# A change to a kernel

A Trainium2 kernel in raw Bass. Each change is traced through the code before it is run; then its result is given, and at the end why.

## The inputs

From the reference program:

~~~python
kernel_name = 'mk_gnn_preln_d2_gnn_r16_192b42'
~~~

The reference program's inputs, by name, type and shape:

~~~text
x: float32 [3125, 256]
src: int32 [100000]
dst: int32 [100000]
edge_attr_64: float32 [100000, 64]
edge_type_16: int32 [100000]
L0_gnn_W1: float32 [320, 256]
L0_gnn_b1: float32 [256]
L0_gnn_W2: float32 [256, 256]
L0_gnn_b2: float32 [256]
L0_gnn_Wg: float32 [320, 256]
L0_gnn_bg: float32 [256]
L0_gnn_gamma: float32 [256]
L0_gnn_beta: float32 [256]
L1_gnn_Wf: float32 [16, 256, 256]
L1_gnn_Wb: float32 [16, 256, 256]
L1_gnn_loop_weight: float32 [256, 256]
L1_gnn_forward_bias: float32 [256]
L1_gnn_backward_bias: float32 [256]
L1_gnn_self_bias: float32 [256]
~~~

## The kernel

This version passes the check below. Parts that the changes do not touch are left out, as marked.

~~~python
import concourse.bass as bass
from concourse import mybir
from contextlib import ExitStack
F32 = mybir.dt.float32
F32R = mybir.dt.float32r
I32 = mybir.dt.int32
ALU = mybir.AluOpType
ACT = mybir.ActivationFunctionType
AX = mybir.AxisListType
RMAX = bass.bass_isa.ReduceOp.max
P = 128
NODES, H, DE, RELS = 3125, 256, 64, 16
EDGES = 100000
NB = -(-NODES // P)
NPAD = NB * P
LAST = NODES - (NB - 1) * P
J = 4
SE = J * P
ST = -(-EDGES // SE)
COLS = ST * J
HK = H // P
AW = H + 2
NQ = RELS
EPS = 1e-5
NW = 15
OB = 6
SI = COLS // 8
S1 = 12
T1 = 2 * SI + NQ // 2 + 1
S2 = SI // 4 + 1
T2 = T1 + 2 * SI + 4
RG = 4
RI = P // RG
RR = COLS // RG
RP = ST // RG
GS = 4
QS = 24
assert ST == GS + QS * NQ // 2 and QS % GS == 0 and QS == NB - 1
assert ST % 2 == 0 and NQ % 2 == 0 and NB % 5 == 0 and (NB - 1) % OB == 0
assert ST % GS == 0 and COLS % RG == 0 and ST % RG == 0 and SI == S1 * (NQ // 2) + 2 == 2 * (S2 + QS)
def gnn_program(nc, x, dst_l, src_l, typ_l, ea_t, W1, b1, W2, b2, Wg, bg, gamma, beta,
                Wrel, Wl, fbias, bbias, sbias, out):
    ptab = nc.dram_tensor("ptab", (NPAD, 2 * H), F32, kind="Internal").ap()
    proj = [nc.dram_tensor(f"proj{d}", (RELS * NPAD, H), F32, kind="Internal").ap() for d in range(2)]
    sorted1 = nc.dram_tensor("sorted1", (P, COLS), F32, kind="Internal").ap()
    sorted2 = nc.dram_tensor("sorted2", (P, COLS), F32, kind="Internal").ap()
    ctx = ExitStack()
    with ctx:
        def sb(name, shape, dt=F32):
            return ctx.enter_context(nc.sbuf_tensor(name, shape, dt))
        def pb(name, shape):
            return ctx.enter_context(nc.psum_tensor(name, shape, F32))
        def sem(name):
            return ctx.enter_context(nc.semaphore(name))
# ... lines 55 to 78 left out
        dst_f = sb("dst_f", [P, COLS])
        src_f = sb("src_f", [P, COLS])
        row_src = sb("row_src", [P, COLS], I32)
# ... lines 82 to 84 left out
        row_dst = sb("row_dst", [P, COLS], I32)
# ... lines 86 to 88 left out
        gslot = sb("gslot", [P, GS, J], I32)
# ... lines 90 to 116 left out
        hT = hr[:, 0:12800].rearrange("p (c k n) -> p c k n", c=2, k=HK)
        wsp = hr[:, 12800:16896].rearrange("p (a c k f) -> p a c k f", a=2, c=2, k=HK)
        slot_iota, slot_base = srt[:, 0:P].bitcast(I32), srt[:, P:P + NB].bitcast(I32)
        onehot2 = [t.rearrange("p (a j n) -> p a j n", j=J, n=P) for t in (fa[:, 8192:8192 + GS * SE], fa[:, 4224:4224 + 3 * SE])]
        PARTS = ((1, 0), (0, 1), (0, 0))
# ... lines 122 to 125 left out
        pslots = [pu[:, 0, :], pu[:, 1, :], pg[:, 0:2, :].rearrange("p j f -> p (j f)"),
                  pg[:, 2:4, :].rearrange("p j f -> p (j f)"), pc[:, 0:2, :].rearrange("p j f -> p (j f)")]
# ... lines 128 to 151 left out
        s_wlo = sem("s_wlo")
# ... lines 153 to 165 left out
        s_in1 = sem("s_in1")
        s_out2 = sem("s_out2")
        s_plan = sem("s_plan")
        s_rows = sem("s_rows")
        s_gath = [[sem(f"s_gath{k}_{h}") for h in range(GS if k else 2)] for k in range(3)]
        s_back = sem("s_back")
        s_ea = [sem(f"s_ea{k}") for k in range(2)]
# ... lines 173 to 187 left out
        s_sagg = sem("s_sagg")
        s_sadd = sem("s_sadd")
        s_done = [None] + [sem(f"s_done{k}") for k in (1, 2)]
        s_rows2 = sem("s_rows2")
        s_xagg = [sem(f"s_xagg{k}") for k in range(3)]
        s_self = sem("s_self")
        s_selfadd = sem("s_selfadd")
# ... lines 195 to 197 left out
        s_pev = [sem(f"s_pev{k}") for k in range(5)]
        s_pst = [sem(f"s_pst{k}") for k in range(5)]
# ... lines 200 to 203 left out
        block = ctx.enter_context(nc.Block())
        def past(s, n):
            return not isinstance(s, int) or s >= n
        def evacuate(eng, copy, q, b):
            n = b % 5
            eng.wait_ge(s_proj, NB * q + b + 1)
            if b >= 5:
                eng.wait_ge(s_pst[n], 16 * (5 * q + b // 5))
            elif past(q, 1):
                eng.wait_ge(s_pst[n], 16 * 5 * q)
            copy(pstage[n].rearrange("p r f -> p (r f)"), pslots[n]).then_inc(s_pev[n], 1)
        def supertiles(eng):
            yield 0, 0, 0
            yield 1, 1, 0
            with eng.Fori(0, ST // 2 - 1) as i:
                yield 2 * i + 2, 0, i + 1
                yield 2 * i + 3, 1, i + 1
        def windows_of(eng, k, s, n):
            _, words = nc.values_load_multi_w_load_instructions(
                win[k][0:1, bass.ds(s, n)], engines=(eng.engine,), min_val=0, max_val=(1 << 24) - 1,
                skip_runtime_bounds_check_because="the program packs them")
            return [(bounded(eng, w & 31), bounded(eng, (w >> 5) & 31), (w >> 10) & 0x3FFF) for w in words]
        def bounded(eng, v):
            return eng.snap(nc.s_assert_within(v, 0, NB - 1, skip_runtime_bounds_check_because="they are blocks' numbers"))
        def quads(eng):
            for n in range(GS):
                yield n, n, 0
            with eng.Fori(1, ST // GS) as i:
                for n in range(GS):
                    yield GS * i + n, n, i
        @block.sync
        def _(sp):
            for t, a in ((dst_i, dst_l), (src_t, src_l), (typ_i, typ_l)):
                sp.dma_start(t[:, :], a).then_inc(s_idx, 16)
# ... lines 238 to 256 left out
            for s, par, pair in supertiles(sp):
                if past(s, 2):
                    sp.wait_ge(s_eal, s - 1)
                for h in range(2):
                    sp.dma_start(ea[h * DE:(h + 1) * DE, par, :],
                                 ea_t[bass.ds(s, 1), :, :].rearrange("o d e -> (o d) e")).then_inc(s_ea[par], 16)
            wv = Wrel.rearrange("(q r) (k p) f -> q p k r f", r=2, p=P)
            pv = [proj[d].rearrange("(q r b p) f -> q p b r f", r=2, b=NB, p=P) for d in range(2)]
            def load_weights(q, par):
                for kk in range(HK):
                    sp.dma_start(wraw[:, par, kk, :, :],
                                 wv[bass.ds(q, 1), :, kk, :, :].rearrange("q p r f -> (q p) r f")).then_inc(s_wrel[par], 16)
            def store_projections(q, d):
                for b in range(NB):
                    n = b % 5
                    sp.wait_ge(s_pev[n], 5 * q + b // 5 + 1)
                    sp.dma_start(pv[d][bass.ds(q - d * (NQ // 2), 1), :, b, :, :].rearrange("q p r f -> (q p) r f"),
                                 pstage[n]).then_inc(s_pst[n], 16)
            def relations(i, d, last=False):
                for u in range(2):
                    q = 2 * i + u
                    store_projections(q, d)
                    if not last:
                        sp.wait_ge(s_wlo, q + 1)
                        load_weights(q + 2, u)
            sp.wait_ge(s_core, ST)
# ... lines 283 to 291 left out
            for g in range(RG):
                sp.dma_start(key[g * RI:(g + 1) * RI, :].rearrange("i (k r) -> i k r", r=RR),
                             sorted1.rearrange("(k i) (g r) -> g i k r", i=RI, r=RR)[g]).then_inc(s_in1, 16)
            with sp.Fori(NQ // 4, NQ // 4 + 2) as i:
                relations(i, 1)
            sp.wait_ge(s_sort, T2)
            sp.dma_start(sorted2, srt[:, :]).then_inc(s_out2, 16)
            sp.wait_ge(s_out2, 16)
# ... lines 300 to 304 left out
                relations(i, 1)
            relations(NQ // 2 - 1, 1, last=True)
            for n in range(5):
                sp.wait_ge(s_pst[n], 16 * 5 * NQ)
            for b in range(0, NB - 1, OB):
                sp.wait_ge(s_final, b + OB)
                sp.dma_start(out[b * P:(b + OB) * P, :].rearrange("(b p) f -> p b f", p=P), res[:, b:b + OB, :]).then_inc(s_out, 16)
# ... lines 312 to 315 left out
        def _(pool):
            nc.gpsimd.iota(slot_iota, pattern=[[1, P]], base=0, channel_multiplier=0)
            nc.gpsimd.iota(slot_base, pattern=[[P, NB]], base=0, channel_multiplier=0)
            nc.gpsimd.memset(ident[:, :], 0.0)
            nc.gpsimd.memset(ones_row[:, :], 1.0).then_inc(s_pool, 1)
            pool.wait_ge(s_pool, 1)
            nc.gpsimd.affine_select(out=ident[:, :], in_=ident[:, :], compare_op=ALU.not_equal, fill=1.0,
                                    base=0, pattern=[[-1, P]], channel_multiplier=1).then_inc(s_memset, 1)
            def reduce_windows(k):
                pool.wait_ge(s_wmm[k], 1)
                nc.gpsimd.partition_all_reduce(wall[k].rearrange("p a s -> p (a s)"),
                                               wred.rearrange("p a s -> p (a s)"), P, RMAX).then_inc(s_wall[k], 1)
            for k in range(3):
                for c, more in ((s_xoh[k], 0), (s_xagg[k], 0), (s_xadd[k], 1)):
                    pool.sem_inc(c, NB + more)
            reduce_windows(0)
            for k in range(2):
                pool.wait_ge(s_tabst[k], 16 * ((NB + 1 - k) // 2))
            pool.wait_ge(s_ready, 1)
            for s, n, rnd in quads(pool):
                if past(s, 2):
                    pool.wait_ge(s_u, s - 1)
                    pool.wait_ge(s_gsum, s - 1)
                pool.wait_ge(s_plan, GS // 2 * rnd + n // 2 + 1)
                pool.sem_inc(s_go, 1)
                for j in range(J):
                    pool.indirect_dma_start(pbuf[:, n % 2, j, :], None, ptab[:, :],
                                            bass.IndirectOffsetOnAxis(ap=slot[:, n, j:j + 1], axis=0)
                                            ).then_inc(s_gath[0][n % 2], 16)
            pool.wait_ge(s_zero[0], 1)
            for k in (1, 2):
                if k == 2:
                    reduce_windows(1)
                for n in range(5):
                    pool.wait_ge(s_pst[n], 16 * 5 * (NQ // 2) * k)
                for s, n, rnd in quads(pool):
                    if past(s, GS):
                        pool.wait_ge(s_done[k], s - GS + 1)
                    elif k == 2:
                        pool.wait_ge(s_done[1], ST)
                    pool.wait_ge(s_rows if k == 1 else s_rows2, GS // 2 * rnd + n // 2 + 1)
                    pool.sem_inc(s_go, 1)
                    for j in range(J):
                        pool.indirect_dma_start(gbuf[:, n, j, 0:H], None, proj[k - 1][:, :],
                                                bass.IndirectOffsetOnAxis(ap=gslot[:, n, j:j + 1], axis=0)
                                                ).then_inc(s_gath[k][n], 16)
        @block.scalar
        def _(act):
            def sqrt_var(k):
                act.wait_ge(s_var[k], 1)
                nc.scalar.activation(rstd[:, :], mv[:, :, 1], ACT.Sqrt, bias=eps_t[:, 0:1]).then_inc(s_std[k], 1)
            def normalise(k, b, src, func):
                if b == 0:
                    act.wait_ge(s_norm[k], 1)
                nc.scalar.activation(acc[:, b, 0:H], src[:, b, 0:H], func, bias=nmr[:, b:b + 1],
                                     scale=rstd[:, b:b + 1]).then_inc(s_h[k], 1)
# ... lines 372 to 379 left out
            def features_high(s, par, pair):
                act.wait_ge(s_ea[par], 32 * (pair + 1))
                if past(s, 2):
                    act.wait_ge(s_u, s - 1)
                    act.wait_ge(s_g, s - 1)
                nc.scalar.copy(eas[:, par, :], ea[:, par, :]).then_inc(s_eah, 1)
            def relu_high(s, par):
                act.wait_ge(s_u, s + 1)
                if past(s, 2):
                    act.wait_ge(s_core, s - 1)
                for k in range(HK):
                    last = nc.scalar.activation(uT[:, par, 0, k, :], pu[:, k, :], ACT.Relu)
                last.then_inc(s_relu, 1)
            def gates(s, par):
                act.wait_ge(s_gsum, s + 1)
                nc.scalar.activation(gate[:, par, :, :], gate[:, par, :, :], ACT.Sigmoid).then_inc(s_gate, 1)
            def messages_high(s, par):
                act.wait_ge(s_msg, s + 1)
                if past(s, 2):
                    act.wait_ge(s_add[0], s - 1)
                nc.scalar.copy(msg[:, par, 0, :, :], gate[:, par, :, :]).then_inc(s_mhi, 1)
            def take_plan(s, n):
                nc.scalar.copy(slot[:, n:n + 2, :].rearrange("p a c -> p (a c)"),
                               src_t[:, bass.ds(J * s, 2 * J)]).then_inc(s_plan, 1)
# ... lines 404 to 427 left out
            def transposed_high(b):
                act.wait_ge(s_tr[1], b + 1)
                nc.scalar.copy(hT[:, 0, :, b * P:(b + 1) * P],
                               pa[:, b % 2, 0:H].rearrange("p (k n) -> p k n", k=HK)).then_inc(s_hhi, 1)
            for b in range(NB):
                normalise(2, b, res, ACT.Relu)
                if b >= 1:
                    transposed_high(b - 1)
            transposed_high(NB - 1)
            def relations(i, next_i, every=False):
                for u in range(2):
                    if next_i is True or u == 0:
                        weights_high(2 * i + u + 1, 1 - u, i + u)
                    for b in range(NB):
                        if every or b % 5 % 2 == 0:
                            evacuate(act, nc.scalar.copy, 2 * i + u, b)
            def weights_high(q, par, half):
                act.wait_ge(s_wrel[par], 16 * HK * (half + 1))
                if past(q, 2):
                    act.wait_ge(s_proj, NB * (q - 1))
                nc.scalar.copy(wsp[:, par, 0, :, :].rearrange("p k f -> p (k f)"),
                               wraw[:, par, :, :, :].rearrange("p k r f -> p (k r f)")).then_inc(s_whi, 1)
            weights_high(0, 0, 0)
            relations(0, True, every=True)
            with act.Fori(1, NQ // 4) as i:
                relations(i, True, every=True)
            with act.Fori(NQ // 4, NQ // 2 - 1) as i:
                relations(i, True)
            relations(NQ // 2 - 1, False)
            def take_rows2(s, n, rnd):
                for h in (n, n + 1):
                    if past(rnd, 1):
                        act.wait_ge(s_gath[2][h], 16 * J * rnd)
                    else:
                        act.wait_ge(s_gath[1][h], 16 * J * (ST // GS))
                nc.scalar.copy(gslot[:, n:n + 2, :].rearrange("p a j -> p (a j)"),
                               row_dst[:, bass.ds(J * s, 2 * J)]).then_inc(s_rows2, 1)
            act.wait_ge(s_wmm[1], 1)
            for n in range(0, GS, 2):
                take_rows2(n, n, 0)
            for b in range(NB):
                act.wait_ge(s_mean, b + 1)
                nc.scalar.copy(acc[:, b, :], iota[:, 0:1].to_broadcast([P, AW])).then_inc(s_zero[1], 1)
            with act.Fori(1, ST // GS) as i:
                for n in range(0, GS, 2):
                    take_rows2(GS * i + n, n, i)
        @block.tensor
        def _(pe):
            def transposes(k, b):
                pe.wait_ge(s_h[2 * k], b + 1)
                if b >= 2:
                    pe.wait_ge(s_hT[k], b - 1)
                for kk in range(HK):
                    last = nc.tensor.transpose(pa[:, b % 2, kk * P:(kk + 1) * P], acc[:, b, kk * P:(kk + 1) * P], ident[:, :])
                last.then_inc(s_tr[k], 1)
            def table(b):
                pe.wait_ge(s_hT[0], b + 1)
                if b >= 2:
                    pe.wait_ge(s_tabc, b - 1)
                for kk in range(HK):
                    nc.tensor.matmul(pu[:, b % 2, :], hTt[:, b % 2, kk, :], wtop[:, kk, :], start=(kk == 0), stop=False)
                nc.tensor.matmul(pu[:, b % 2, :], ones_row[:, :], brow[:, :], start=False, stop=True).then_inc(s_tab, 1)
            def own(b):
                pe.wait_ge(s_hT[1], b + 1)
                if b >= 2:
                    pe.wait_ge(s_selfadd, b - 1)
                for n, (a, c) in enumerate(PARTS):
                    for kk in range(HK):
                        last = nc.tensor.matmul(pu[:, b % 2, 0:H], hT[:, a, kk, b * P:(b + 1) * P], w2s[:, c, kk, :],
                                                start=(n == kk == 0), stop=(n == 2 and kk == HK - 1))
                last.then_inc(s_self, 1)
# ... lines 499 to 562 left out
            def sum_messages(s, par, w):
                sum_edges(0, s, par, [msg[:, par, c, :, :] for c in (1, 0)], (s_mlo, s + 1), H, w)
            def sum_messages_further(par, w):
                sum_further(0, par, [msg[:, par, c, :, :] for c in (1, 0)], H, w)
            def sum_projections(k, s, n, rnd, w):
                sum_edges(k, s, n % 2, [gbuf[:, n, :, :]], (s_gath[k][n], 16 * J * (rnd + 1)), AW, w)
                sum_further(k, n % 2, [gbuf[:, n, :, :]], AW, w)
            def sum_backward(s, n, rnd, w):
                lo, hi, wx = w
                def products2(out, at):
                    for j in range(J):
                        last = nc.tensor.matmul(out[:, 0:AW], onehot2[at // GS][:, at % GS, j, :], gbuf[:, n, j, :],
                                                start=(j == 0), stop=(j == J - 1))
                    return last
# ... lines 577 to 614 left out
                    transposes(1, b + 1)
                own(b)
            pe.wait_ge(s_selfadd, NB)
            def project(q, u, b, d):
                n = b % 5
                if b >= 5 or past(q, 1):
                    pe.wait_ge(s_pev[n], 5 * q + b // 5)
                if d:
                    nc.tensor.matmul(pslots[n].rearrange("p (r f) -> p r f", r=2), ones_k[:, :],
                                     bias_k[:, 1:2, :].to_broadcast([P, 2, H]), start=True, stop=False)
                for m, (a, c) in enumerate(PARTS):
                    for kk in range(HK):
                        last = nc.tensor.matmul(pslots[n], hT[:, a, kk, b * P:(b + 1) * P], wsp[:, u, c, kk, :],
                                                start=(not d and m == 0 and kk == 0), stop=(m == 2 and kk == HK - 1))
                last.then_inc(s_proj, 1)
            def forward_relations(i):
                for u in range(2):
                    pe.wait_ge(s_wlo, 2 * i + u + 1)
                    for b in range(NB):
                        project(2 * i + u, u, b, 0)
            forward_relations(0)
            with pe.Fori(1, NQ // 4) as i:
                forward_relations(i)
            for n, w in enumerate(windows_of(pe, 0, 0, GS)):
                sum_projections(1, n, n, 0, w)
            with pe.Fori(0, NQ // 4) as i:
                for u in range(2):
                    q = 2 * i + NQ // 2 + u
                    pe.wait_ge(s_wlo, q + 1)
                    project(q, u, 0, 1)
                    for m in range(QS):
                        project(q, u, m + 1, 1)
                        t = QS * u + m
                        if m % GS == 0:
                            w = windows_of(pe, 0, 2 * QS * i + GS + t, GS)
                        sum_projections(1, 2 * QS * i + GS + t, m % GS, 2 * QS // GS * i + 1 + t // GS, w[m % GS])
            pe.wait_ge(s_add[1], ST)
            pe.wait_ge(s_win[1], 1)
            for s, n, rnd in quads(pe):
# ... lines 654 to 657 left out
        def _(dve):
            n_link = [0]
            def link(ins):
                n_link[0] += 1
                ins.then_inc(s_dve, 1)
                dve.wait_ge(s_dve, n_link[0])
# ... lines 664 to 685 left out
            def add_own(b):
                dve.wait_ge(s_self, b + 1)
                last = nc.vector.scalar_tensor_tensor(out=res[:, b, :], in0=pu[:, b % 2, 0:H], scalar=2.0,
                                                      in1=res[:, b, :], op0=ALU.mult, op1=ALU.add)
                last.then_inc(s_selfadd, 1)
            def window_extremes(k, blk):
                v = blk.rearrange("p (s j) -> p s j", j=J)
                nc.vector.tensor_reduce(wred[:, 0, :], v, AX.X, ALU.max)
                link(nc.vector.tensor_reduce(wred[:, 1, :], v, AX.X, ALU.min))
                nc.vector.tensor_scalar(wred[:, 1, :], wred[:, 1, :], -1.0, None, ALU.mult).then_inc(s_wmm[k], 1)
# ... lines 696 to 731 left out
            def split(parts, raw):
                link(nc.vector.tensor_copy(parts[0], raw))
                nc.vector.tensor_tensor(parts[1], raw, parts[0], ALU.subtract)
            def split_row(parts, raw):
                link(nc.vector.tensor_copy(parts, raw))
                link(nc.vector.tensor_tensor(raw, raw, parts, ALU.subtract))
                link(nc.vector.tensor_scalar(parts, parts, ident[0:2, 0:1], None, ALU.mult))
                link(nc.vector.scalar_tensor_tensor(out=parts, in0=raw, scalar=ident[0:2, 1:2], in1=parts,
                                                    op0=ALU.mult, op1=ALU.add))
# ... lines 741 to 753 left out
            def add_gathered(s, par, pair):
                dve.wait_ge(s_g, s + 1)
                dve.wait_ge(s_gath[0][par], 16 * J * (pair + 1))
                if past(s, 2):
                    dve.wait_ge(s_mlo, s - 1)
                nc.vector.tensor_tensor(gate[:, par, :, :], pg[:, :, :], pbuf[:, par, :, H:2 * H], ALU.add).then_inc(s_gsum, 1)
            def features_low(s, par):
                dve.wait_ge(s_eah, s + 1)
                low = slice(DE, 2 * DE)
                nc.vector.tensor_tensor(eas[low, par, :], ea[low, par, :], eas[low, par, :], ALU.subtract).then_inc(s_eal, 1)
            def relu_low(s, par):
                dve.wait_ge(s_relu, s + 1)
                nc.vector.scalar_tensor_tensor(out=uT[:, par, 1, :, :], in0=pu[:, :, :], scalar=0.0, in1=uT[:, par, 0, :, :],
                                               op0=ALU.max, op1=ALU.subtract).then_inc(s_ulo, 1)
            def one_hot(k, s, par, keys, w):
                lo, hi, wx = w
                if past(s, 2):
                    dve.wait_ge(s_agg[k], s - 1)
                compare(k, par, lo, s, keys).then_inc(s_oh[k], 1)
            def compare(k, at, b, s, keys):
                nodes = (iota_p if k else iota[:, :]).unsqueeze(1).to_broadcast([P, J, P])
                own_keys = keys[:, bass.ds(J * s, J)].unsqueeze(2).to_broadcast([P, J, P])
                return nc.vector.scalar_tensor_tensor(out=(onehot0, onehot, onehot2[at // GS])[k][:, at % GS, :, :], in0=nodes, scalar=base[:, bass.ds(b, 1)],
                                                      in1=own_keys, op0=ALU.add, op1=ALU.is_equal)
            def messages(s, par):
                dve.wait_ge(s_core, s + 1)
                dve.wait_ge(s_gate, s + 1)
                nc.vector.tensor_tensor(gate[:, par, :, :], gate[:, par, :, :], pc[:, :, :], ALU.mult).then_inc(s_msg, 1)
            def messages_low(s, par):
                dve.wait_ge(s_mhi, s + 1)
                if past(s, 2):
                    dve.wait_ge(s_add[0], s - 1)
                nc.vector.tensor_tensor(msg[:, par, 1, :, :], gate[:, par, :, :], msg[:, par, 0, :, :],
                                        ALU.subtract).then_inc(s_mlo, 1)
            def add_sums(k, s, par, keys, width, w):
                lo, hi, wx = w
                def add_block(b):
                    dve.wait_ge(s_add[k], s + 1)
                    dve.wait_ge(s_xadd[k], wx + b)
                    dve.wait_ge(s_xagg[k], wx + b)
                    t = acc[:, bass.ds(b, 1), 0:width].rearrange("p o f -> p (o f)")
                    nc.vector.tensor_tensor(t, t, pa[:, 1 - par, 0:width], ALU.add).then_inc(s_xadd[k], 1)
                with dve.If(hi > lo):
                    compare(k, 2, bounded(dve, lo + 1), s, keys).then_inc(s_xoh[k], 1)
                dve.wait_ge(s_xadd[k], wx + lo + 1)
                if past(s, 1):
                    dve.wait_ge(s_add[k], s)
                dve.wait_ge(s_agg[k], s + 1)
                t = acc[:, bass.ds(lo, 1), 0:width].rearrange("p o f -> p (o f)")
                nc.vector.tensor_tensor(t, t, pa[:, par, 0:width], ALU.add).then_inc(s_add[k], 1)
                with dve.If(hi > lo):
                    with dve.If(hi > lo + 1):
                        with dve.Fori(lo + 2, hi + 1) as b:
                            add_block(b - 1)
                            compare(k, 2, b, s, keys).then_inc(s_xoh[k], 1)
                    add_block(hi)
                dve.sem_inc(s_done[k], 1)
            def compare2(s, n, w):
                lo, hi, wx = w
                if past(s, GS):
                    dve.wait_ge(s_agg[2], s - GS + 1)
                compare(2, n, lo, s, src_f).then_inc(s_oh[2], 1)
                if past(s, 2):
                    dve.wait_ge(s_sagg, s - 1)
                compare(2, GS + n % 2, bounded(dve, lo + 1), s, src_f).then_inc(s_soh, 1)
            def add2(s, n, w):
                lo, hi, wx = w
                def add(b, sums):
                    t = acc[:, bass.ds(b, 1), :].rearrange("p o f -> p (o f)")
                    return nc.vector.tensor_tensor(t, t, sums[:, 0:AW], ALU.add)
                dve.wait_ge(s_xadd[2], wx + lo + 2)
                if past(s, 1):
                    dve.wait_ge(s_sadd, s)
                dve.wait_ge(s_agg[2], s + 1)
                add(lo, first_sums[n]).then_inc(s_add[2], 1)
                dve.wait_ge(s_add[2], s + 1)
                dve.wait_ge(s_sagg, s + 1)
                add(bounded(dve, lo + 1), second_sums[n % 2]).then_inc(s_sadd, 1)
                with dve.If(hi > lo + 1):
                    with dve.Fori(lo + 2, hi + 1) as b:
                        dve.wait_ge(s_xadd[2], wx + b)
                        compare(2, GS + 2, b, s, src_f).then_inc(s_xoh[2], 1)
                        dve.wait_ge(s_sadd, s + 1)
                        dve.wait_ge(s_xagg[2], wx + b)
                        add(b, further_sums).then_inc(s_xadd[2], 1)
                dve.sem_inc(s_done[2], 1)
# ... lines 840 to 851 left out
                def add_block(b):
                    dve.wait_ge(s_add[0], s + 1)
                    dve.wait_ge(s_xadd[0], wx + b)
                    dve.wait_ge(s_xagg[0], wx + b)
                    t = acc[:, bass.ds(b, 1), 0:H].rearrange("p o f -> p (o f)")
                    nc.vector.tensor_tensor(t, t, pa[:, 1 - par, 0:H], ALU.add).then_inc(s_xadd[0], 1)
# ... lines 858 to 924 left out
            def weights_low(q, par):
                dve.wait_ge(s_whi, q + 1)
                nc.vector.tensor_tensor(wsp[:, par, 1, :, :].rearrange("p k f -> p (k f)"),
                                        wraw[:, par, :, :, :].rearrange("p k r f -> p (k r f)"),
                                        wsp[:, par, 0, :, :].rearrange("p k f -> p (k f)"), ALU.subtract).then_inc(s_wlo, 1)
            def sort_step(before, c):
                if not isinstance(before, int) or before > 0:
                    dve.wait_ge(s_sort, before)
                    dve.sem_inc(s_step, 1)
                top = tops[:, 8 * c:8 * c + 8]
                nc.vector.max(out=top, in_=key[:, :]).then_inc(s_sort, 1)
                dve.wait_ge(s_sort, before + 1)
                dve.sem_inc(s_step, 1)
                nc.vector.match_replace(out=key[:, :], in_to_replace=top, in_values=key[:, :], imm_value=0.0).then_inc(s_sort, 1)
            def keep_sorted(before, it, n):
                if not isinstance(it, int):
                    it = dve.snap(nc.s_assert_within(it, 0, SI - n, skip_runtime_bounds_check_because="the callers see to it"))
                dve.wait_ge(s_sort, before)
                nc.vector.tensor_copy(srt[:, bass.ds(8 * it, 8 * n)], tops[:, 0:8 * n]).then_inc(s_sort, 1)
            def forward_relations(i):
                for u in range(2):
                    weights_low(2 * i + u + 1, 1 - u)
                    before = (2 * S1 + 1) * (2 * i + u)
                    for n in range(S1):
                        sort_step(before + 2 * n, n)
                    keep_sorted(before + 2 * S1, S1 * (2 * i + u), S1)
            def sort_rest():
                rest = SI - S1 * (NQ // 2)
                before = T1 - 2 * rest - 1
                for n in range(rest):
                    sort_step(before + 2 * n, n)
                keep_sorted(before + 2 * rest, SI - rest, rest)
            def sort_region(i, u, half):
                before = T1 + (SI + 2) * i + (2 * S2 + 1) * u
                steps = S2 - u
                if u == half == 0:
                    dve.wait_ge(s_in1, 16 * RG)
                for c in range(2 * half, steps if half == QS // 2 - 1 else 2 * half + 2):
                    sort_step(before + 2 * c, c)
                if half == QS // 2 - 1:
                    keep_sorted(before + 2 * steps, SI // 2 * i + S2 * u, steps)
            weights_low(0, 0)
            forward_relations(0)
            with dve.Fori(1, NQ // 4) as i:
                forward_relations(i)
            sort_rest()
            def take_rows(k, s, n):
                table = row_src[:, :] if k == 1 else row_dst[:, :]
                if not isinstance(s, int):
                    s = dve.snap(nc.s_assert_within(s, 0, ST - 2, skip_runtime_bounds_check_because="an If sees to the last"))
                nc.vector.tensor_copy(gslot[:, n:n + 2, :].rearrange("p a j -> p (a j)"),
                                      table[:, bass.ds(J * s, 2 * J)]).then_inc(s_rows, 1)
            def order_by_source():
                dve.wait_ge(s_back, 16 * RG * (P // RI))
                key_i, blk_i = key[:, :].bitcast(I32), src_blk.bitcast(I32)
                link(nc.vector.tensor_scalar(row_dst[:, :], key_i, 16, 4095, ALU.logical_shift_right, ALU.bitwise_and))
                link(nc.vector.tensor_copy(src_f[:, :], row_dst[:, :]))
                link(nc.vector.tensor_scalar(blk_i, key_i, 23, 31, ALU.logical_shift_right, ALU.bitwise_and))
                link(nc.vector.tensor_copy(src_blk, blk_i))
                link(nc.vector.tensor_scalar(row_dst[:, :], key_i, 65535, None, ALU.bitwise_and))
                window_extremes(1, src_blk)
# ... lines 986 to 993 left out
                for b in range(NB):
                    nc.vector.scalar_tensor_tensor(out=res[:, b, :], in0=acc[:, b, 0:H], scalar=inv[:, b:b + 1],
                                                   in1=res[:, b, :], op0=ALU.mult, op1=ALU.add).then_inc(done, 1)
            take_rows(1, 0, 0)
            take_rows(1, 2, 2)
            w = windows_of(dve, 0, 0, GS)
            one_hot(1, 0, 0, dst_f, w[0])
            for n in range(1, GS):
                one_hot(1, n, n % 2, dst_f, w[n])
                add_sums(1, n - 1, 1 - n % 2, dst_f, AW, w[n - 1])
                if n == 2:
                    take_rows(1, GS, 0)
            with dve.Fori(0, NQ // 4) as i:
                with dve.If(i > NQ // 4 - 2):
                    order_by_source()
                for u in range(2):
                    q = 2 * i + NQ // 2 + u
                    for m in range(QS):
                        s = 2 * QS * i + GS + QS * u + m
                        if m % GS == 0:
                            w = windows_of(dve, 0, s - 1, GS + 1)
                        if m % 2 == 1:
                            with dve.If(i < 2):
                                sort_region(i, u, m // 2)
                        one_hot(1, s, m % 2, dst_f, w[m % GS + 1])
                        add_sums(1, s - 1, 1 - m % 2, dst_f, AW, w[m % GS])
                        if m % 2 == 0 and not (u == 1 and m == QS - 2):
                            take_rows(1, s + 2, (m + 2) % GS)
                        elif m % 2 == 0:
                            with dve.If(i < NQ // 4 - 1):
                                take_rows(1, s + 2, (m + 2) % GS)
                        if (m + 1) % 5 % 2 == 1:
                            evacuate(dve, nc.vector.tensor_copy, q, m + 1)
                        if m == 1 and u == 0:
                            weights_low(q + 1, 1)
                        elif m == 1:
                            with dve.If(i < NQ // 4 - 1):
                                weights_low(q + 1, 0)
            w = windows_of(dve, 0, ST - 1, 1)[0]
            add_sums(1, ST - 1, 1, dst_f, AW, w)
            dve.wait_ge(s_xadd[1], w[2] + w[1] + 1)
# ... lines 1035 to 1039 left out
            dve.wait_ge(s_zero[1], NB)
            def backward_quad(i, last=False):
                w = windows_of(dve, 1, GS * i, GS + (0 if last else 2))
                for n in range(GS):
                    if n + 2 < len(w):
                        compare2(GS * i + n + 2, (n + 2) % GS, w[n + 2])
                    add2(GS * i + n, n, w[n])
                return w
            for n in range(5):
                dve.wait_ge(s_pst[n], 16 * 5 * NQ)
            for n, w in enumerate(windows_of(dve, 1, 0, 2)):
                compare2(n, n, w)
            backward_quad(0)
            with dve.Fori(1, ST // GS - 1) as i:
                backward_quad(i)
            w = backward_quad(ST // GS - 1, last=True)[-1]
            dve.wait_ge(s_xadd[2], w[2] + w[1] + 1)
            dve.wait_ge(s_sadd, ST)
            mean(2, s_final)
_INS = ['x', 'dst_l', 'src_l', 'typ_l', 'ea_t', 'W1', 'b1', 'W2', 'b2', 'Wg', 'bg', 'gamma', 'beta',
        'Wrel', 'Wl', 'fbias', 'bbias', 'sbias']
def kernel(**inputs):
# ... lines 1062 to 1064 left out
    def order(a, fill):
        a = np.asarray(a)
        full = np.full((ST * SE,) + a.shape[1:], fill, a.dtype)
        full[:EDGES] = a
        return full.reshape((ST, P, J) + a.shape[1:])
# ... lines 1070 to 1083 left out
    for name in _INS:
        a = np.ascontiguousarray(named[name])
        arrays["in_" + name] = a
        args.append(nc.dram_tensor("in_" + name, a.shape, mybir.dt.from_np(a.dtype), kind="ExternalInput").ap())
    args.append(nc.dram_tensor("out_0", (NODES, H), F32, kind="ExternalOutput").ap())
# ... lines 1089 to 1092 left out
~~~

## The check

Each version is built for the chip and then run in the instruction-level simulator with its race detector on. The run must end, and the outputs must be finite and agree with the reference within bounds. A version can fail by a data race, a semaphore race, a deadlock, NaN or inf, wrong values, a read of memory that it has not written, or a refusal by the build. The simulator fills memory that was never written with NaN and refuses most reads of bytes that still belong to an earlier tile.

## Change 1, to the kernel above

~~~diff
--- before.py
+++ after.py
@@ -28,13 +28,14 @@
 S1 = 12
 T1 = 2 * SI + NQ // 2 + 1
 S2 = SI // 4 + 1
-T2 = T1 + 2 * SI + 4
 RG = 4
 RI = P // RG
 RR = COLS // RG
 RP = ST // RG
 GS = 4
 QS = 24
+QQ = QS // GS
+T2 = T1 + (2 * GS + 1) * QQ * (NQ // 4) + 5
 assert ST == GS + QS * NQ // 2 and QS % GS == 0 and QS == NB - 1
 assert ST % 2 == 0 and NQ % 2 == 0 and NB % 5 == 0 and (NB - 1) % OB == 0
 assert ST % GS == 0 and COLS % RG == 0 and ST % RG == 0 and SI == S1 * (NQ // 2) + 2 == 2 * (S2 + QS)
@@ -166,7 +167,7 @@
         s_in1 = sem("s_in1")
         s_out2 = sem("s_out2")
         s_plan = sem("s_plan")
-        s_rows = sem("s_rows")
+        s_rows = [None] + [sem(f"s_rows{k}") for k in (1, 2)]
         s_gath = [[sem(f"s_gath{k}_{h}") for h in range(GS if k else 2)] for k in range(3)]
         s_back = sem("s_back")
         s_ea = [sem(f"s_ea{k}") for k in range(2)]
@@ -188,7 +189,6 @@
         s_sagg = sem("s_sagg")
         s_sadd = sem("s_sadd")
         s_done = [None] + [sem(f"s_done{k}") for k in (1, 2)]
-        s_rows2 = sem("s_rows2")
         s_xagg = [sem(f"s_xagg{k}") for k in range(3)]
         s_self = sem("s_self")
         s_selfadd = sem("s_selfadd")
@@ -204,13 +204,18 @@
         block = ctx.enter_context(nc.Block())
         def past(s, n):
             return not isinstance(s, int) or s >= n
-        def evacuate(eng, copy, q, b):
-            n = b % 5
+        def loop(eng, first, end):
+            eng.addr_align(256)
+            return eng.Fori(first, end)
+        def place(q, b):
+            return (GS, q) if b == 0 else ((b - 1) % GS, QQ * q + (b - 1) // GS)
+        def quad_place(q, r, n):
+            return n, QQ * q + r
+        def evacuate(eng, copy, q, b, at):
+            n, use = at
             eng.wait_ge(s_proj, NB * q + b + 1)
-            if b >= 5:
-                eng.wait_ge(s_pst[n], 16 * (5 * q + b // 5))
-            elif past(q, 1):
-                eng.wait_ge(s_pst[n], 16 * 5 * q)
+            if past(use, 1):
+                eng.wait_ge(s_pst[n], 16 * use)
             copy(pstage[n].rearrange("p r f -> p (r f)"), pslots[n]).then_inc(s_pev[n], 1)
         def supertiles(eng):
             yield 0, 0, 0
@@ -223,6 +228,9 @@
                 win[k][0:1, bass.ds(s, n)], engines=(eng.engine,), min_val=0, max_val=(1 << 24) - 1,
                 skip_runtime_bounds_check_because="the program packs them")
             return [(bounded(eng, w & 31), bounded(eng, (w >> 5) & 31), (w >> 10) & 0x3FFF) for w in words]
+        def bounded_to(eng, v, most):
+            return v if isinstance(v, int) else eng.snap(nc.s_assert_within(
+                v, 0, most, skip_runtime_bounds_check_because="an If sees to the last"))
         def bounded(eng, v):
             return eng.snap(nc.s_assert_within(v, 0, NB - 1, skip_runtime_bounds_check_because="they are blocks' numbers"))
         def quads(eng):
@@ -231,6 +239,9 @@
             with eng.Fori(1, ST // GS) as i:
                 for n in range(GS):
                     yield GS * i + n, n, i
+        def forward_quads(eng, i, u):
+            with loop(eng, 0, QQ) as r:
+                yield r, GS + 2 * QS * i + QS * u + GS * r, 2 * QQ * i + QQ * u + r + 1
         @block.sync
         def _(sp):
             for t, a in ((dst_i, dst_l), (src_t, src_l), (typ_i, typ_l)):
@@ -268,8 +279,8 @@
                                  wv[bass.ds(q, 1), :, kk, :, :].rearrange("q p r f -> (q p) r f")).then_inc(s_wrel[par], 16)
             def store_projections(q, d):
                 for b in range(NB):
-                    n = b % 5
-                    sp.wait_ge(s_pev[n], 5 * q + b // 5 + 1)
+                    n, use = place(q, b)
+                    sp.wait_ge(s_pev[n], use + 1)
                     sp.dma_start(pv[d][bass.ds(q - d * (NQ // 2), 1), :, b, :, :].rearrange("q p r f -> (q p) r f"),
                                  pstage[n]).then_inc(s_pst[n], 16)
             def relations(i, d, last=False):
@@ -305,7 +316,7 @@
                 relations(i, 1)
             relations(NQ // 2 - 1, 1, last=True)
             for n in range(5):
-                sp.wait_ge(s_pst[n], 16 * 5 * NQ)
+                sp.wait_ge(s_pst[n], 16 * NQ * (1 if n == GS else QQ))
             for b in range(0, NB - 1, OB):
                 sp.wait_ge(s_final, b + OB)
                 sp.dma_start(out[b * P:(b + OB) * P, :].rearrange("(b p) f -> p b f", p=P), res[:, b:b + OB, :]).then_inc(s_out, 16)
@@ -347,13 +358,13 @@
                 if k == 2:
                     reduce_windows(1)
                 for n in range(5):
-                    pool.wait_ge(s_pst[n], 16 * 5 * (NQ // 2) * k)
+                    pool.wait_ge(s_pst[n], 16 * (NQ // 2) * k * (1 if n == GS else QQ))
                 for s, n, rnd in quads(pool):
                     if past(s, GS):
                         pool.wait_ge(s_done[k], s - GS + 1)
                     elif k == 2:
                         pool.wait_ge(s_done[1], ST)
-                    pool.wait_ge(s_rows if k == 1 else s_rows2, GS // 2 * rnd + n // 2 + 1)
+                    pool.wait_ge(s_rows[k], GS // 2 * rnd + n // 2 + 1)
                     pool.sem_inc(s_go, 1)
                     for j in range(J):
                         pool.indirect_dma_start(gbuf[:, n, j, 0:H], None, proj[k - 1][:, :],
@@ -434,13 +445,33 @@
                 if b >= 1:
                     transposed_high(b - 1)
             transposed_high(NB - 1)
-            def relations(i, next_i, every=False):
+            def take_rows(k, s, n, rnd):
+                for h in (n, n + 1):
+                    if past(rnd, 1):
+                        act.wait_ge(s_gath[k][h], 16 * J * rnd)
+                    elif k == 2:
+                        act.wait_ge(s_gath[1][h], 16 * J * (ST // GS))
+                nc.scalar.copy(gslot[:, n:n + 2, :].rearrange("p a j -> p (a j)"),
+                               (row_src if k == 1 else row_dst)[:, bass.ds(J * s, 2 * J)]).then_inc(s_rows[k], 1)
+            def forward_relations(i):
                 for u in range(2):
-                    if next_i is True or u == 0:
-                        weights_high(2 * i + u + 1, 1 - u, i + u)
+                    weights_high(2 * i + u + 1, 1 - u, i + u)
                     for b in range(NB):
-                        if every or b % 5 % 2 == 0:
-                            evacuate(act, nc.scalar.copy, 2 * i + u, b)
+                        evacuate(act, nc.scalar.copy, 2 * i + u, b, place(2 * i + u, b))
+            def backward_relations(i, last=False):
+                for u in range(2):
+                    q = 2 * i + NQ // 2 + u
+                    if not (last and u):
+                        weights_high(q + 1, 1 - u, i + NQ // 4 + u)
+                    evacuate(act, nc.scalar.copy, q, 0, place(q, 0))
+                    for r, s, t in forward_quads(act, i, u):
+                        for n in range(GS):
+                            evacuate(act, nc.scalar.copy, q, GS * r + 1 + n, quad_place(q, r, n))
+                            if n % 2 == 1 and not (last and u):
+                                take_rows(1, s + GS + n - 1, n - 1, t + 1)
+                            elif n % 2 == 1:
+                                with act.If(r < QQ - 1):
+                                    take_rows(1, bounded_to(act, s + GS + n - 1, ST - 2), n - 1, t + 1)
             def weights_high(q, par, half):
                 act.wait_ge(s_wrel[par], 16 * HK * (half + 1))
                 if past(q, 2):
@@ -448,29 +479,24 @@
                 nc.scalar.copy(wsp[:, par, 0, :, :].rearrange("p k f -> p (k f)"),
                                wraw[:, par, :, :, :].rearrange("p k r f -> p (k r f)")).then_inc(s_whi, 1)
             weights_high(0, 0, 0)
-            relations(0, True, every=True)
-            with act.Fori(1, NQ // 4) as i:
-                relations(i, True, every=True)
-            with act.Fori(NQ // 4, NQ // 2 - 1) as i:
-                relations(i, True)
-            relations(NQ // 2 - 1, False)
-            def take_rows2(s, n, rnd):
-                for h in (n, n + 1):
-                    if past(rnd, 1):
-                        act.wait_ge(s_gath[2][h], 16 * J * rnd)
-                    else:
-                        act.wait_ge(s_gath[1][h], 16 * J * (ST // GS))
-                nc.scalar.copy(gslot[:, n:n + 2, :].rearrange("p a j -> p (a j)"),
-                               row_dst[:, bass.ds(J * s, 2 * J)]).then_inc(s_rows2, 1)
+            forward_relations(0)
+            with loop(act, 1, NQ // 4) as i:
+                forward_relations(i)
+            for t in range(2):
+                for n in range(0, GS, 2):
+                    take_rows(1, GS * t + n, n, t)
+            with act.Fori(0, NQ // 4 - 1) as i:
+                backward_relations(i)
+            backward_relations(NQ // 4 - 1, last=True)
             act.wait_ge(s_wmm[1], 1)
             for n in range(0, GS, 2):
-                take_rows2(n, n, 0)
+                take_rows(2, n, n, 0)
             for b in range(NB):
                 act.wait_ge(s_mean, b + 1)
                 nc.scalar.copy(acc[:, b, :], iota[:, 0:1].to_broadcast([P, AW])).then_inc(s_zero[1], 1)
-            with act.Fori(1, ST // GS) as i:
+            with loop(act, 1, ST // GS) as i:
                 for n in range(0, GS, 2):
-                    take_rows2(GS * i + n, n, i)
+                    take_rows(2, GS * i + n, n, i)
         @block.tensor
         def _(pe):
             def transposes(k, b):
@@ -615,39 +641,39 @@
                     transposes(1, b + 1)
                 own(b)
             pe.wait_ge(s_selfadd, NB)
-            def project(q, u, b, d):
-                n = b % 5
-                if b >= 5 or past(q, 1):
-                    pe.wait_ge(s_pev[n], 5 * q + b // 5)
+            def project(q, u, b, at, d):
+                n, use = at
+                w = wsp[:, u, :, :, :] if isinstance(u, int) else wsp[:, bass.ds(u, 1), :, :, :].rearrange("p o c k f -> p (o c) k f")
+                if past(use, 1):
+                    pe.wait_ge(s_pev[n], use)
                 if d:
                     nc.tensor.matmul(pslots[n].rearrange("p (r f) -> p r f", r=2), ones_k[:, :],
                                      bias_k[:, 1:2, :].to_broadcast([P, 2, H]), start=True, stop=False)
                 for m, (a, c) in enumerate(PARTS):
                     for kk in range(HK):
-                        last = nc.tensor.matmul(pslots[n], hT[:, a, kk, b * P:(b + 1) * P], wsp[:, u, c, kk, :],
+                        last = nc.tensor.matmul(pslots[n], hT[:, a, kk, b * P:(b + 1) * P], w[:, c, kk, :],
                                                 start=(not d and m == 0 and kk == 0), stop=(m == 2 and kk == HK - 1))
                 last.then_inc(s_proj, 1)
             def forward_relations(i):
                 for u in range(2):
                     pe.wait_ge(s_wlo, 2 * i + u + 1)
                     for b in range(NB):
-                        project(2 * i + u, u, b, 0)
+                        project(2 * i + u, u, b, place(2 * i + u, b), 0)
             forward_relations(0)
             with pe.Fori(1, NQ // 4) as i:
                 forward_relations(i)
             for n, w in enumerate(windows_of(pe, 0, 0, GS)):
                 sum_projections(1, n, n, 0, w)
-            with pe.Fori(0, NQ // 4) as i:
-                for u in range(2):
-                    q = 2 * i + NQ // 2 + u
-                    pe.wait_ge(s_wlo, q + 1)
-                    project(q, u, 0, 1)
-                    for m in range(QS):
-                        project(q, u, m + 1, 1)
-                        t = QS * u + m
-                        if m % GS == 0:
-                            w = windows_of(pe, 0, 2 * QS * i + GS + t, GS)
-                        sum_projections(1, 2 * QS * i + GS + t, m % GS, 2 * QS // GS * i + 1 + t // GS, w[m % GS])
+            with loop(pe, 0, NQ // 2) as i:
+                q = i + NQ // 2
+                pe.wait_ge(s_wlo, q + 1)
+                u = pe.snap(nc.s_assert_within(q & 1, 0, 1))
+                project(q, u, 0, place(q, 0), 1)
+                for m in range(QS):
+                    project(q, u, m + 1, place(q, m + 1), 1)
+                    if m % GS == 0:
+                        w = windows_of(pe, 0, QS * i + GS + m, GS)
+                    sum_projections(1, QS * i + GS + m, m % GS, QQ * i + 1 + m // GS, w[m % GS])
             pe.wait_ge(s_add[1], ST)
             pe.wait_ge(s_win[1], 1)
             for s, n, rnd in quads(pe):
@@ -954,26 +980,16 @@
                 for n in range(rest):
                     sort_step(before + 2 * n, n)
                 keep_sorted(before + 2 * rest, SI - rest, rest)
-            def sort_region(i, u, half):
-                before = T1 + (SI + 2) * i + (2 * S2 + 1) * u
-                steps = S2 - u
-                if u == half == 0:
-                    dve.wait_ge(s_in1, 16 * RG)
-                for c in range(2 * half, steps if half == QS // 2 - 1 else 2 * half + 2):
-                    sort_step(before + 2 * c, c)
-                if half == QS // 2 - 1:
-                    keep_sorted(before + 2 * steps, SI // 2 * i + S2 * u, steps)
+            def sort_second(quads_before, c, last=False):
+                before = T1 + (2 * GS + 1) * quads_before + 2 * c
+                sort_step(before, c)
+                if last:
+                    keep_sorted(before + 2, GS * quads_before, c + 1)
             weights_low(0, 0)
             forward_relations(0)
-            with dve.Fori(1, NQ // 4) as i:
+            with loop(dve, 1, NQ // 4) as i:
                 forward_relations(i)
             sort_rest()
-            def take_rows(k, s, n):
-                table = row_src[:, :] if k == 1 else row_dst[:, :]
-                if not isinstance(s, int):
-                    s = dve.snap(nc.s_assert_within(s, 0, ST - 2, skip_runtime_bounds_check_because="an If sees to the last"))
-                nc.vector.tensor_copy(gslot[:, n:n + 2, :].rearrange("p a j -> p (a j)"),
-                                      table[:, bass.ds(J * s, 2 * J)]).then_inc(s_rows, 1)
             def order_by_source():
                 dve.wait_ge(s_back, 16 * RG * (P // RI))
                 key_i, blk_i = key[:, :].bitcast(I32), src_blk.bitcast(I32)
@@ -994,41 +1010,32 @@
                 for b in range(NB):
                     nc.vector.scalar_tensor_tensor(out=res[:, b, :], in0=acc[:, b, 0:H], scalar=inv[:, b:b + 1],
                                                    in1=res[:, b, :], op0=ALU.mult, op1=ALU.add).then_inc(done, 1)
-            take_rows(1, 0, 0)
-            take_rows(1, 2, 2)
             w = windows_of(dve, 0, 0, GS)
             one_hot(1, 0, 0, dst_f, w[0])
             for n in range(1, GS):
                 one_hot(1, n, n % 2, dst_f, w[n])
                 add_sums(1, n - 1, 1 - n % 2, dst_f, AW, w[n - 1])
-                if n == 2:
-                    take_rows(1, GS, 0)
-            with dve.Fori(0, NQ // 4) as i:
-                with dve.If(i > NQ // 4 - 2):
+            def forward_sums(i, u, sorting=False, last=False):
+                if not last:
+                    weights_low(2 * i + NQ // 2 + u + 1, 1 - u)
+                for r, s, t in forward_quads(dve, i, u):
+                    w = windows_of(dve, 0, s - 1, GS + 1)
+                    for n in range(GS):
+                        one_hot(1, s + n, n % 2, dst_f, w[n + 1])
+                        add_sums(1, s + n - 1, 1 - n % 2, dst_f, AW, w[n])
+                        if sorting:
+                            sort_second(2 * QQ * i + QQ * u + r, n, last=(n == GS - 1))
+            dve.wait_ge(s_in1, 16 * RG)
+            with dve.Fori(0, NQ // 8) as i:
+                for u in range(2):
+                    forward_sums(i, u, sorting=True)
+            for c in range(2):
+                sort_second(QQ * (NQ // 4), c, last=(c == 1))
+            for i in range(NQ // 8, NQ // 4):
+                if i == NQ // 4 - 1:
                     order_by_source()
                 for u in range(2):
-                    q = 2 * i + NQ // 2 + u
-                    for m in range(QS):
-                        s = 2 * QS * i + GS + QS * u + m
-                        if m % GS == 0:
-                            w = windows_of(dve, 0, s - 1, GS + 1)
-                        if m % 2 == 1:
-                            with dve.If(i < 2):
-                                sort_region(i, u, m // 2)
-                        one_hot(1, s, m % 2, dst_f, w[m % GS + 1])
-                        add_sums(1, s - 1, 1 - m % 2, dst_f, AW, w[m % GS])
-                        if m % 2 == 0 and not (u == 1 and m == QS - 2):
-                            take_rows(1, s + 2, (m + 2) % GS)
-                        elif m % 2 == 0:
-                            with dve.If(i < NQ // 4 - 1):
-                                take_rows(1, s + 2, (m + 2) % GS)
-                        if (m + 1) % 5 % 2 == 1:
-                            evacuate(dve, nc.vector.tensor_copy, q, m + 1)
-                        if m == 1 and u == 0:
-                            weights_low(q + 1, 1)
-                        elif m == 1:
-                            with dve.If(i < NQ // 4 - 1):
-                                weights_low(q + 1, 0)
+                    forward_sums(i, u, last=(u == 1 and i == NQ // 4 - 1))
             w = windows_of(dve, 0, ST - 1, 1)[0]
             add_sums(1, ST - 1, 1, dst_f, AW, w)
             dve.wait_ge(s_xadd[1], w[2] + w[1] + 1)
@@ -1050,7 +1057,7 @@
             for n, w in enumerate(windows_of(dve, 1, 0, 2)):
                 compare2(n, n, w)
             backward_quad(0)
-            with dve.Fori(1, ST // GS - 1) as i:
+            with loop(dve, 1, ST // GS - 1) as i:
                 backward_quad(i)
             w = backward_quad(ST // GS - 1, last=True)[-1]
             dve.wait_ge(s_xadd[2], w[2] + w[1] + 1)
~~~

### Trace

1. Hunks in order.
 - T2 is redefined and QQ = QS // GS added.
 - s_rows becomes a list of two and s_rows2 disappears.
 - `place`, `quad_place` and `loop` are added, and evacuate takes a slot and a use count (pstage, pslots, s_pst, s_pev).
 - `bounded_to` and `forward_quads` are added.
 - sync: store_projections uses place; the final s_pst wait is reworded.
 - gpsimd: the s_pst wait and the s_rows wait are reworded.
 - scalar: take_rows for k = 1 moves here (gslot, row_src), and all evacuations are done here.
 - tensor: project takes a slot; one loop of eight trips with a dynamic wsp index.
 - vector: sort_second replaces sort_region; forward_sums replaces the large loop; take_rows and evacuate leave this engine.
 - The last hunk only turns one Fori into loop.

2. Constants: NB = 25, ST = 196, COLS = 784, SI = 98, T1 = 2·98 + 8 + 1 = 205, QQ = 6. New T2 = 205 + 9·6·4 + 5 = 426. Does the sort deliver 426? Vector trips i = 0, 1 with u = 0, 1 and r = 0..5 give 24 quads of 4 steps (8 increments) plus one keep, so 216. The two closing steps add 4 + 1. The first quad starts at 205, the second at 214, quad 23 at 412 and the tail at 421; the last keep waits 425 and makes 426. Steps 96 + 2 = 98 = SI, and the last `it` is 96 with n = 2. Counts agree.

3. Is `tops` overwritten before keep_sorted has read it? The next quad's first sort_step waits `before`, which includes the keep's increment. That wait orders them. `dve.wait_ge(s_in1, 16 * RG)` now stands once, ahead of the loop and ahead of the first read of the reloaded key.

4. Rows on the scalar engine. Can gslot be overwritten while a gather reads it? `act.wait_ge(s_gath[k][h], 16 * J * rnd)` asks 64 for round 1, i.e. round 0's four gathers complete. The next round's gathers need s_rows first, so no later increment can fill the count. Rounds 0 and 1 come up front; the loop takes t + 1 with t = 12i + 6u + r + 1, so 2 at the first trip and 48 at i = 3, u = 1, r = 4. r = 5 is cut by `act.If(r < QQ - 1)`. 49 rounds give 98 increments; gpsimd's last wait is 2·48 + 1 + 1 = 98. Match.
 The writer of row_src is in left-out lines, so its ordering against the scalar read cannot be settled here.

5. Can take_rows block the scalar engine for ever? After block 4r + 4 it waits for round t in slots 2 and 3, whose gathers need `s_done[1]` at 4t, i.e. supertile 4t − 1 added. The tensor engine issues that supertile's sums before block 4r + 1, and the vector engine adds it after one_hot(4t), with no scalar wait between. At a relation's start, `weights_high(q + 1)` needs s_proj = 25q, and all those blocks were evacuated in the previous pass. The vector engine's `weights_low` waits for that. No cycle appears in this pass. The sync engine's T2 wait depends on supertile sums up to 98, all issued before q = 12 needs new stores.

6. wsp by `bass.ds(u, 1)`: q = 8 gives u = 0, q = 9 gives 1, q = 15 gives 1, agreeing with the parity that weights_high wrote. Rounds `QQ * i + 1 + m // GS` equal (24i + 4 + m) // 4. Consistent.

7. Slots. place(q, 0) = (4, q); others give slot (b − 1) % 4 with use 6q + (b − 1)//4. So for each relation slots 0 to 3 are stored six times and slot 4 once. Over 16 relations, `s_pst[0..3]` end at 16·96 = 1536 and `s_pst[4]` at 16·16 = 256. Each user should follow:
 - evacuate: `eng.wait_ge(s_pst[n], 16 * use)`; for q = 15, b = 0 it asks 240, reachable.
 - sync's store: s_pev at use + 1; at most 96, or 16 on slot 4. Reachable.
 - sync's end: 16·16·(1 or 6). Reachable.
 - gpsimd: 16·8·k·(1 or 6); for k = 2 slot 4 asks 256. Reachable.

8. Is there another wait on s_pst? On the vector engine, after backward_quad's definition, stands
 `for n in range(5): dve.wait_ge(s_pst[n], 16 * 5 * NQ)`.
 The last hunk begins at the line after it, `for n, w in enumerate(windows_of(dve, 1, 0, 2))`, and the preceding vector hunk ends well before it at `dve.wait_ge(s_xadd[1], ...)`. So it is unchanged and asks 16·5·16 = 1280 of every slot.
 Slots 0 to 3 pass 1280 on the way to 1536. Slot 4 stops at 256.

9. Could something else raise s_pst[4]? The printed increments are in store_projections, one DMA of 16 per block, and only b = 0 names slot 4. A DMA's full completion raises its semaphore by 16, as the Trainium skill states in its page on DMA bandwidth and descriptors. In the passing version five uses a relation gave exactly 1280 on every slot, and its evacuate waits count those stores alone, so no hidden contribution was being relied on. The old waits on 5q plus use also leave no room for an extra one.

10. Consequence: the vector engine stops at n = 4 before the first compare2. It never raises s_oh[2], s_soh, s_add[2], s_done[2] or s_final. The tensor engine waits in sum_backward's work, gpsimd's k = 2 gathers stop at round 1 on `s_done[2]`, the scalar engine's take_rows(2) for round 2 waits on those gathers, and the sync engine waits `s_final` for its output. Nothing remaining can store slot 4 again.

11. Other places: bounded_to guards the last rows with the If; the PSUM slot reuse is ordered by `pe.wait_ge(s_pev[n], use)`; `loop`'s addr_align has no rule given, so nothing is concluded from it.

12. Weighing: the new counts in steps 2 to 7 hold together. The stale wait of step 8 is met on every schedule and cannot be satisfied, 256 against 1280. The forecast is a run that hangs at the start of the backward sums.

Verdict before the run: it deadlocks (chance of passing: 3 in 100).

### Result

The version deadlocked.

~~~text
DeadlockException: Deadlock detected!
simulate(): machine quiescent with 5 timeline(s) still parked — deadlock:
  The program has branches, so an instruction said to be still to come may never run.
  Core 0: DVE is stuck at I-12246 (TensorLoad, kernel.py:227): s_pst4 (Sem213) is 256 and must be >= 1280. Everything found on this core that adds to it has run; SP I-1089 (DMACopy, kernel.py:284) is the last in program order.
  Core 0: PE is stuck at I-6604 (EventSemaphore, just before kernel.py:600): s_oh2 (Sem176) is 0 and must be >= 1. DVE I-12249 (TensorScalarPtr, kernel.py:802) would add 1, but comes 3 instructions after I-12246, where DVE is stuck; 11 more instructions would add to it.
  Core 0: SP is stuck at I-1144 (DMACopy, kernel.py:322): s_final (Sem217) is 0 and must be >= 6. DVE I-13331 (TensorScalarPtr, kernel.py:1011) would add 1, but comes 370 instructions after I-12246, where DVE is stuck; 24 more instructions would add to it.
  Core 0: ACT is stuck at I-2947 (EventSemaphore, just before kernel.py:454): s_gath2_0 (Sem158) is 64 and must be >= 128. PL I-1551 (DMACopy, kernel.py:370) would add 16, but comes 3 instructions after I-13494, where PL is stuck; 3 more instructions would add to it.
  Core 0: PL is stuck at I-13494 (FusedRegOps, just before kernel.py:370): s_done2 (Sem193) is 0 and must be >= 1. DVE I-12370 (EventSemaphore, just before kernel.py:802) would add 1, but comes 41 instructions after I-12246, where DVE is stuck; 11 more instructions would add to it.
~~~

## Trying a fix

Step 8 found this fault. DVE is stuck where s_pst4 is 256 and must be >= 1280: that is slot 4 under `dve.wait_ge(s_pst[n], 16 * 5 * NQ)`, left over from five uses a relation. The other four engines' waits follow from it. The wait needs the counts sync's end already asks, 1536 and 256.

~~~diff
--- before.py
+++ after.py
@@ -1054,5 +1054,5 @@
                 return w
             for n in range(5):
-                dve.wait_ge(s_pst[n], 16 * 5 * NQ)
+                dve.wait_ge(s_pst[n], 16 * NQ * (1 if n == GS else QQ))
             for n, w in enumerate(windows_of(dve, 1, 0, 2)):
                 compare2(n, n, w)
~~~

The wait now asks 1536 of slots 0 to 3 and 256 of slot 4, exactly what sixteen relations store, so it ends and still covers every projection store. For slots 0 to 3 the old 1280 would also have passed too early. The backward sums were not reached in the failing run, so a race or wrong values could still show there, as could an ordering fault that is only reported at the end. Chance of passing: 85 in 100.

The patched version passed the check.

The pass confirms that slot 4's wait was the fault: the backward sums now run to the end, and no second fault showed behind it. On a chip the patched version was not run. The patch cures the fault. It gives up nothing of the change and adds no order beyond what the wait was for, since each slot is asked for exactly its final count. The printed waits on `s_pst` in the sync and gpsimd blocks already carry the factor.

## Why change 1 failed

The deciding rule is the code's arithmetic: a wait for more than a semaphore's final count never ends. Before the change these lines were protected because 25 blocks over five slots gave every slot the same number of uses, so one constant, `16 * 5 * NQ`, was the final count of each. A chip would hang too (not run); the Trainium skill's page on debugging hangs names unsatisfiable semaphore waits as a cause.

The trace in hindsight. Step 8 decided it: it found the wait between two hunks, unchanged, and set it against the final counts of step 7. Step 9 excluded another source of increments, and the message confirms that with all adders run. Step 10's chain matches all five stuck engines, including the scalar engine's round 2 wait and the gather loop stopped at round 1.

Step 4 left the ordering of the row_src writer open because those lines are left out, and step 11 left `addr_align` open. The patched version passes with both unchanged, which settles them for the simulator only.

To carry over. When a change alters how uses are spread over slots that each have a counting semaphore, recompute the final count of every slot and check it against each wait on that semaphore on every engine, including waits that lie between the diff's hunks.
